# MLP phase: output-tile stores moved from the SP queue to the Activation queue, with SP keeping the x1 reloads

A Trainium2 kernel in raw Bass, reviewed for correctness before it was run.

## The reference

~~~python
import numpy as np
import jax
import jax.numpy as jnp
def _softmax(x, axis=-1):
    return jax.nn.softmax(x, axis=axis)
def _gelu(x):
    return jax.nn.gelu(x, approximate=True)
def _silu(x):
    return jax.nn.silu(x)
def _sigmoid(x):
    return jax.nn.sigmoid(x)
def _layernorm(x, axis=-1, eps=1e-05):
    m = jnp.mean(x, axis=axis, keepdims=True)
    v = jnp.var(x, axis=axis, keepdims=True)
    return (x - m) / jnp.sqrt(v + eps)
def _scatter_add(tgt, idx, src, axis=0):
    return tgt.at[idx].add(src)
def _segment_sum(src, seg, n):
    return jax.ops.segment_sum(src, seg, n)
kernel_name = 'mk_cond_seq_d1_seqx_r2_9217c8'
def setup_inputs(seed: int=0):
    np.random.seed(seed)
    _w = jnp.asarray
    def _rec_inputs():
        import jax
        import jax.numpy as jnp
        _rk = jax.random.key(seed)
        x = 1.648e-05 + 1 * jax.random.normal(jax.random.fold_in(_rk, 1), (2, 2048, 576), jnp.float32)
        _lenS = 2048 - jax.random.randint(jax.random.fold_in(_rk, 7), (2,), 0, max(1, 2048 // 4) + 1, jnp.int32)
        _lenS2 = 2048 - jax.random.randint(jax.random.fold_in(_rk, 8), (2,), 0, max(1, 2048 // 4) + 1, jnp.int32)
        cond_1152 = 0.00914911 + 1.00357 * jax.random.normal(jax.random.fold_in(_rk, 11), (2, 576), jnp.float32)
        return (x, cond_1152)
    x, cond_1152 = _rec_inputs()
    def _L0_cond_setup():
        import jax, jax.numpy as jnp
        import numpy as np
        DIM = 576
        HEADS = 16
        HEAD_DIM = DIM // HEADS
        HIDDEN = int(DIM * 4.0)
        EPS = 1e-12
        def rmsnorm(x, g, d):
            n = jnp.linalg.norm(x, axis=-1, keepdims=True)
            return x / jnp.maximum(n, EPS) * d ** 0.5 * g
        def modulate(x, scale, shift):
            return x * (1.0 + scale[:, None, :]) + shift[:, None, :]
        key = jax.random.key(seed)
        ks = jax.random.split(key, 12)
        B, N = (8, 512)
        s = 0.02
        return {'x': jax.random.normal(ks[0], (B, N, DIM), jnp.float32), 'c': jax.random.normal(ks[1], (B, DIM), jnp.float32), 'g1': jnp.ones((1,), jnp.float32), 'g2': jnp.ones((1,), jnp.float32), 'qkv_w': jax.random.normal(ks[2], (3 * DIM, DIM), jnp.float32) * s, 'qkv_b': jnp.zeros((3 * DIM,), jnp.float32), 'qg': jnp.ones((1,), jnp.float32), 'kg': jnp.ones((1,), jnp.float32), 'proj_w': jax.random.normal(ks[3], (DIM, DIM), jnp.float32) * s, 'proj_b': jnp.zeros((DIM,), jnp.float32), 'fc1_w': jax.random.normal(ks[4], (HIDDEN, DIM), jnp.float32) * s, 'fc1_b': jnp.zeros((HIDDEN,), jnp.float32), 'fc2_w': jax.random.normal(ks[5], (DIM, HIDDEN), jnp.float32) * s, 'fc2_b': jnp.zeros((DIM,), jnp.float32), 'ada_w': jax.random.normal(ks[6], (6 * DIM, DIM), jnp.float32) * s, 'ada_b': jnp.zeros((6 * DIM,), jnp.float32)}
    _L0_cond_all = _L0_cond_setup()
    _L0_cond_in = {k: v for k, v in _L0_cond_all.items() if k in ('g1', 'g2', 'qkv_w', 'qkv_b', 'qg', 'kg', 'proj_w', 'proj_b', 'fc1_w', 'fc1_b', 'fc2_w', 'fc2_b', 'ada_w', 'ada_b')}
    del _L0_cond_all
    return {'x': x, 'cond_1152': cond_1152, 'L0_cond_g1': _L0_cond_in['g1'], 'L0_cond_g2': _L0_cond_in['g2'], 'L0_cond_qkv_w': _L0_cond_in['qkv_w'], 'L0_cond_qkv_b': _L0_cond_in['qkv_b'], 'L0_cond_qg': _L0_cond_in['qg'], 'L0_cond_kg': _L0_cond_in['kg'], 'L0_cond_proj_w': _L0_cond_in['proj_w'], 'L0_cond_proj_b': _L0_cond_in['proj_b'], 'L0_cond_fc1_w': _L0_cond_in['fc1_w'], 'L0_cond_fc1_b': _L0_cond_in['fc1_b'], 'L0_cond_fc2_w': _L0_cond_in['fc2_w'], 'L0_cond_fc2_b': _L0_cond_in['fc2_b'], 'L0_cond_ada_w': _L0_cond_in['ada_w'], 'L0_cond_ada_b': _L0_cond_in['ada_b']}
def reference(x, cond_1152, L0_cond_g1, L0_cond_g2, L0_cond_qkv_w, L0_cond_qkv_b, L0_cond_qg, L0_cond_kg, L0_cond_proj_w, L0_cond_proj_b, L0_cond_fc1_w, L0_cond_fc1_b, L0_cond_fc2_w, L0_cond_fc2_b, L0_cond_ada_w, L0_cond_ada_b):
    import jax
    import jax.numpy as jnp
    def _L0_cond_ref(x, c, g1, g2, qkv_w, qkv_b, qg, kg, proj_w, proj_b, fc1_w, fc1_b, fc2_w, fc2_b, ada_w, ada_b):
        import jax, jax.numpy as jnp
        import numpy as np
        DIM = 576
        HEADS = 16
        HEAD_DIM = DIM // HEADS
        HIDDEN = int(DIM * 4.0)
        EPS = 1e-12
        def rmsnorm(x, g, d):
            n = jnp.linalg.norm(x, axis=-1, keepdims=True)
            return x / jnp.maximum(n, EPS) * d ** 0.5 * g
        def modulate(x, scale, shift):
            return x * (1.0 + scale[:, None, :]) + shift[:, None, :]
        B, N, D = x.shape
        mod = jax.nn.silu(c) @ ada_w.T + ada_b
        shift_msa, scale_msa, gate_msa, shift_mlp, scale_mlp, gate_mlp = jnp.split(mod, 6, axis=-1)
        gate_msa = jnp.tanh(gate_msa)
        gate_mlp = jnp.tanh(gate_mlp)
        h = modulate(rmsnorm(x, g1, D), scale_msa, shift_msa)
        qkv = h @ qkv_w.T + qkv_b
        qkv = qkv.reshape(B, N, 3, HEADS, HEAD_DIM).transpose(2, 0, 3, 1, 4)
        q, k, v = (qkv[0], qkv[1], qkv[2])
        q = rmsnorm(q, qg, HEAD_DIM)
        k = rmsnorm(k, kg, HEAD_DIM)
        q = q * HEAD_DIM ** (-0.5)
        attn = jax.nn.softmax(jnp.einsum('bhqd,bhkd->bhqk', q, k), axis=-1)
        o = jnp.einsum('bhqk,bhkd->bhqd', attn, v)
        o = o.transpose(0, 2, 1, 3).reshape(B, N, D)
        o = o @ proj_w.T + proj_b
        x = x + gate_msa[:, None, :] * o
        h2 = modulate(rmsnorm(x, g2, D), scale_mlp, shift_mlp)
        m = jax.nn.gelu(h2 @ fc1_w.T + fc1_b, approximate=True) @ fc2_w.T + fc2_b
        x = x + gate_mlp[:, None, :] * m
        return x
    x = _L0_cond_ref(x, cond_1152, L0_cond_g1, L0_cond_g2, L0_cond_qkv_w, L0_cond_qkv_b, L0_cond_qg, L0_cond_kg, L0_cond_proj_w, L0_cond_proj_b, L0_cond_fc1_w, L0_cond_fc1_b, L0_cond_fc2_w, L0_cond_fc2_b, L0_cond_ada_w, L0_cond_ada_b)
    return x
_drawn_inputs = setup_inputs
def setup_inputs(seed=0):
    import zlib
    import numpy as np
    out = dict(_drawn_inputs(seed))
    spreads = {'L0_cond_qkv_b': (0.0, 0.588),
     'L0_cond_proj_b': (0.0, 0.285),
     'L0_cond_fc1_b': (0.0, 0.498),
     'L0_cond_fc2_b': (0.0, 0.278),
     'L0_cond_ada_b': (0.0, 0.1)}
    factors = {'L0_cond_qkv_w': 3.176}
    for name, (base, spread) in spreads.items():
        noise = np.random.default_rng([zlib.crc32(name.encode()), seed]).standard_normal(out[name].shape)
        drawn = base * np.exp(spread * noise) if base else spread * noise
        out[name] = jnp.asarray(drawn.astype(out[name].dtype))
    for name, factor in factors.items():
        out[name] = (out[name] * factor).astype(out[name].dtype)
    return out
~~~

## The kernel before

This version passed the check below.

Parts that the change does not touch are left out, as marked.

~~~python
from contextlib import ExitStack
import concourse.bass as bass
import numpy as np
from concourse import mybir
F32 = mybir.dt.float32
F32R = mybir.dt.float32r
ACT = mybir.ActivationFunctionType
ALU = mybir.AluOpType
AX = mybir.AxisListType
P = 128
B, N, D = 2, 2048, 576
H, HD = 16, 36
F = 4 * D
KC = 5
KR = 116
DP = KC * KR
BLK = 512
NIT = N // BLK
TPB = BLK // P
NT = N // P
FC = F // P
PAIRS = H // 2
PW = 3 * 2 * HD
QK = 2 * 2 * HD
PKW = 3 * HD + 2
PKS = 112
VW = 64 + HD + 1
EPS = 1e-12
SHIFT_MSA, SCALE_MSA, GATE_MSA, SHIFT_MLP, SCALE_MLP, GATE_MLP = range(6)
# ... lines 30 to 40 left out
def build(nc, xT, cT, ada, adab, wqkv, qkvb, wp, pb, w1, f1b, w2, f2b, gains, outT):
    qkv_s = nc.dram_tensor("qkv_scratch", (B * NT, P, PAIRS * PW), F32, kind="Internal").ap()
    o_s = nc.dram_tensor("o_scratch", (B * NT, P, D), F32, kind="Internal").ap()
    x1_s = nc.dram_tensor("x1_scratch", (KR, KC, B * N), F32, kind="Internal").ap()
    with ExitStack() as ctx:
        ps = ctx.enter_context(nc.psum_tensor("ps", [P, 8, 512], F32))
        def sb(stack, name, shape, dt=F32):
            return stack.enter_context(nc.sbuf_tensor(name, shape, dt))
# ... lines 49 to 63 left out
        attention_phase(nc, ctx, sb, ps, qkv_s, o_s, w2, ident, bound, bound_hi, w2_hi, w2_lo)
        proj_phase(nc, ctx, sb, ps, o_s, xT, wp, x1_s, ident, mod, gate_b)
        mlp_phase(nc, ctx, sb, ps, x1_s, w1, outT, ones, mod, gate_b, gain, f1b_t, w2_hi, w2_lo)
def qkv_phase(nc, ctx, sb, ps, xT, cT, ada, adab, wqkv, qkvb, pb, f1b, f2b, gains, qkv_s,
              ident, ones, mod, gate_b, gain, qscale, bound, bound_hi, pb_t, f2b_t, f1b_t):
    PIECE = 2 * PW
    NP = PAIRS // 2
    with ExitStack() as st:
        def sem(name):
            return ctx.enter_context(nc.semaphore("a_" + name))
# ... lines 74 to 94 left out
        w_ld, bias_ld = sem("w_ld"), sem("bias_ld")
        x_ld = [sem(f"x_ld{j}") for j in range(2)]
        setup, ident_done, ones_done = sem("setup"), sem("ident_done"), sem("ones_done")
        c_exp, c_one, c_rec, c_silu = sem("c_exp"), sem("c_one"), sem("c_rec"), sem("c_silu")
# ... lines 99 to 108 left out
        MODB, RB = ps[0:KR, 5, :], ps[0:KR, 4, :]
        with nc.Block() as block:
            @block.sync
            def _(sp):
                sp.dma_start(c_t[:], cT).then_inc(c_ld, 16)
                sp.dma_start(adab_t[:], adab).then_inc(small_ld, 16)
                for s in range(2):
                    sp.dma_start(aw[:, s], ada[:, s]).then_inc(aw_ld[s], 16)
                    sp.dma_start(xb[:, s], xT[:, :, s * N:s * N + BLK]).then_inc(x_ld[s], 16)
                for j in range(4):
                    sp.dma_start(gain[:, j:j + 1], gains[j].partition_broadcast(P)).then_inc(gain_ld, 16)
# ... lines 120 to 131 left out
                def body(it, first, last):
                    for r in range(B):
                        for t in range(TPB):
                            tt = TPB * (B * it + r) + t
                            sp.wait_ge(scale_done, tt + 1)
                            sp.dma_start(qkv_s[bass.ds(r * NT + TPB * it + t, 1)].rearrange("a p c -> (a p) c"),
                                         stage[:, t % 2].rearrange("p a c -> p (a c)")).then_inc(st_dma[t % 2], 16)
                        if not last:
                            sp.wait_ge(xr_done, B * it + r + 1)
                            sp.dma_start(xb[:, r], xT[:, :, bass.ds(r * N + BLK * it + BLK, BLK)]).then_inc(x_ld[r], 16)
                iterate(sp, NIT, body)
                for s in range(4, 6):
# ... lines 144 to 153 left out
            def prep_act(act, i, r, part):
                if part == 0:
                    act.wait_ge(x_ld[r], 16 * (i // B + 1) if isinstance(i, int) else 8 * (i - r) + 16)
                    wait(act, hlo_done, i)
                    act.activation(tmp[:], xb[:, r], ACT.Square).then_inc(sq_done, 1)
# ... lines 159 to 357 left out
def attention_phase(nc, ctx, sb, ps, qkv_s, o_s, w2, ident, bound, bound_hi, w2_hi, w2_lo):
    C = NIT
    with ExitStack() as st:
        def sem(name):
            return ctx.enter_context(nc.semaphore("b_" + name))
# ... lines 363 to 383 left out
        TP, OT = ps[0:PKW, 6, :], ps[:, 7, :].rearrange("p (t c) -> p t c", t=TPB)
        NU = B * PAIRS * C
        with nc.Block() as block:
            @block.sync
            def _(sp):
                def load(it, r):
                    sp.dma_start(pair[:, r], qkv_s[r * NT:(r + 1) * NT, :, bass.ds(PW * it, PW)]
                                 .rearrange("t p c -> p t c")).then_inc(pair_ld[r], 16)
                def store(it, r, c):
                    u = C * (B * it + r) + c
                    sp.wait_ge(o_fin, u + 1)
                    sp.dma_start(o_s[r * NT + TPB * c:r * NT + TPB * (c + 1), :, bass.ds(2 * HD * it, 2 * HD)]
                                 .rearrange("t p c -> p t c"),
                                 ofin[:, c % 2].rearrange("p t h d -> p t (h d)")).then_inc(o_dma[c % 2], 16)
# ... lines 398 to 546 left out
            def _(pe):
# ... lines 548 to 586 left out
                def body(it, first, last):
                    for r in range(B):
                        final = last and r == 1
                        for c in range(C):
                            u = C * (B * it + r) + c
                            for kt in range(NT):
# ... lines 593 to 595 left out
                                    scores(r, c, kt + 2, u)
                                elif c + 1 < C:
                                    scores(r, c + 1, kt + 2 - NT, u + 1)
                                elif not final:
                                    scores(1 - r, 0, kt + 2 - NT, u + 1)
                                group, t = divmod(kt, TPB)
                                if group < 2:
                                    if not (final and c == C - 1):
                                        if t == 0:
                                            if group == 0:
                                                pe.wait_ge(q_pack, u + 2)
                                                pe.wait_ge(kT_done, 2 * C + 2 * u if not final else 2 * C + 2 * (NU - C))
                                            pe.wait_ge(qT_done, 2 + 2 * u + group)
                                        turn(qpack, group, t, t == TPB - 1)
                                elif not final:
                                    if t == 0:
                                        if group == 2:
                                            pe.wait_ge(k_pack, u + C + 1)
                                            pe.wait_ge(qT_done, 4 + 2 * u)
                                        else:
                                            pe.wait_ge(kT_done, 2 * C + 2 * u + 1)
                                    turn(kpack, group - 2, t, t == TPB - 1)
                                if kt == 3 and not (first and r == 0 and c == 0):
                                    turn_o(u - 1)
                                if kt == 0:
                                    if c == 0:
                                        pe.wait_ge(v_done, 4 * (B * it + r) + 4)
                                    if not (first and r == 0 and c < 2):
                                        pe.wait_ge(o_evac, u - 1)
                                O = ps[:, 4 + c % 2, :]
                                j = kt % 2
                                pe.matmul(O[0:64], vp[:, r, kt, 0:64], prob[:, j, 0:BLK], start=kt == 0, stop=kt == NT - 1)
                                pe.matmul(O[64:VW], vp[:, r, kt, 64:VW], prob[:, j, BLK:2 * BLK], start=kt == 0,
                                          stop=kt == NT - 1).then_inc(pv_mm, 1)
                iterate(pe, PAIRS, body)
                turn_o(NU - 1)
def proj_phase(nc, ctx, sb, ps, o_s, xT, wp, x1_s, ident, mod, gate_b):
    with ExitStack() as st:
        def sem(name):
            return ctx.enter_context(nc.semaphore("c_" + name))
        ob = sb(st, "ob", [P, B, TPB, DP])
        xb = sb(st, "cxb", [KR, B, KC, BLK])
        wp_raw = sb(st, "wp_raw", [KR, KC, DP])
        wp_hi = sb(st, "wp_hi", [KR, KC, DP], F32R)
        wp_lo = sb(st, "wp_lo", [KR, KC, DP], F32R)
        o_hi = sb(st, "o_hi", [KR, B, KC, BLK], F32R)
        o_lo = sb(st, "o_lo", [KR, B, KC, BLK], F32R)
        gated = sb(st, "gated", [KR, 2, BLK])
        wp_ld = sem("wp_ld")
        o_ld = [sem(f"o_ld{j}") for j in range(B)]
        x_ld = [sem(f"x_ld{j}") for j in range(B)]
        pad_done, whi_done, wlo_done = sem("pad_done"), sem("whi_done"), sem("wlo_done")
        tp, hi_done, lo_done = sem("tp"), sem("hi_done"), sem("lo_done")
        proj_mm, gate_done, x1_done = sem("proj_mm"), sem("gate_done"), sem("x1_done")
        x1_dma = [sem(f"x1_dma{j}") for j in range(B)]
        NB = B * NIT
        with nc.Block() as block:
            @block.sync
            def _(sp):
                sp.dma_start(wp_raw[:], wp).then_inc(wp_ld, 16)
                sp.wait_ge(pad_done, 1)
                def load_o(it, r):
                    sp.dma_start(ob[:, r, :, 0:D], o_s[bass.ds(r * NT + TPB * it, TPB)]
                                 .rearrange("t p c -> p t c")).then_inc(o_ld[r], 16)
                def load_x(it, r):
                    sp.dma_start(xb[:, r], xT[:, :, bass.ds(r * N + BLK * it, BLK)]).then_inc(x_ld[r], 16)
                for r in range(B):
                    load_o(0, r)
                    load_x(0, r)
                def body(it, first, last):
                    for r in range(B):
                        i = B * it + r
                        if not last:
                            sp.wait_ge(tp, KC * (i + 1))
                            load_o(it + 1, r)
                        sp.wait_ge(x1_done, KC * (i + 1))
                        sp.dma_start(x1_s[:, :, bass.ds(r * N + BLK * it, BLK)], xb[:, r]).then_inc(x1_dma[r], 16)
                        if not last:
                            sp.wait_ge(x1_dma[r], 16 * (it + 1))
                            load_x(it + 1, r)
                iterate(sp, NIT, body)
                for r in range(B):
                    sp.wait_ge(x1_dma[r], 16 * NIT)
            @block.scalar
            def _(act):
                act.wait_ge(wp_ld, 16)
                act.activation(wp_hi[:], wp_raw[:], ACT.Copy).then_inc(whi_done, 1)
                def turn_hi(i, r, k):
                    act.wait_ge(tp, KC * i + k + 1)
                    act.activation(o_hi[:, r, k], ps[0:KR, (r + k) % 2, :], ACT.Copy).then_inc(hi_done, 1)
                for k in range(KC):
                    turn_hi(0, 0, k)
                def body(it, first, last):
                    for r in range(B):
                        i = B * it + r
                        for m in range(KC):
                            j = (KC * r + m) % 2
                            act.wait_ge(proj_mm, KC * i + m + 1)
                            if not (first and r == 0 and m < 2):
                                act.wait_ge(x1_done, KC * i + m - 1)
                            act.activation(gated[:, j], ps[0:KR, 2 + j, :], ACT.Identity, bias=gate_b[:, 0, m, r:r + 1],
                                           scale=mod[:, GATE_MSA, m, r:r + 1]).then_inc(gate_done, 1)
                            if not (last and r == 1):
                                turn_hi(i + 1, 1 - r, m)
                iterate(act, NIT, body)
            @block.vector
            def _(dve):
                dve.memset(ob[:, :, :, D:DP], 0.0).then_inc(pad_done, 1)
                dve.wait_ge(whi_done, 1)
                dve.tensor_tensor(wp_lo[:], wp_raw[:], f32(wp_hi[:]), ALU.subtract).then_inc(wlo_done, 1)
                def turn_lo(i, r, k):
                    dve.wait_ge(hi_done, KC * i + k + 1)
                    dve.tensor_tensor(o_lo[:, r, k], ps[0:KR, (r + k) % 2, :], f32(o_hi[:, r, k]),
                                      ALU.subtract).then_inc(lo_done, 1)
                for k in range(KC):
                    turn_lo(0, 0, k)
                def body(it, first, last):
                    for r in range(B):
                        i = B * it + r
                        for m in range(KC):
                            j = (KC * r + m) % 2
                            dve.wait_ge(gate_done, KC * i + m + 1)
                            if m == 0:
                                dve.wait_ge(x_ld[r], 16 * (it + 1))
                            dve.tensor_tensor(xb[:, r, m], xb[:, r, m], gated[:, j], ALU.add).then_inc(x1_done, 1)
                            if not (last and r == 1):
                                turn_lo(i + 1, 1 - r, m)
                iterate(dve, NIT, body)
            @block.tensor
            def _(pe):
                def turn(it, i, r, k, early):
                    if k == 0:
                        pe.wait_ge(o_ld[r], 16 * (it + 1))
                    if not (early and k < 2):
                        pe.wait_ge(lo_done, KC * i + k - 1)
                    for t in range(TPB):
                        mm = pe.transpose(ps[0:KR, (r + k) % 2, t * P:(t + 1) * P],
                                          ob[:, r, t, k * KR:(k + 1) * KR], ident[:])
                    mm.then_inc(tp, 1)
                for k in range(KC):
                    turn(0, 0, 0, k, True)
                pe.wait_ge(wlo_done, 1)
                def body(it, first, last):
                    for r in range(B):
                        i = B * it + r
                        pe.wait_ge(lo_done, KC * (i + 1))
                        for m in range(KC):
                            j = (KC * r + m) % 2
                            if not (first and r == 0 and m < 2):
                                pe.wait_ge(gate_done, KC * i + m - 1)
                            for k in range(KC):
                                for n, (w, a) in enumerate(((wp_hi, o_hi), (wp_lo, o_hi), (wp_hi, o_lo))):
                                    mm = pe.matmul(ps[0:KR, 2 + j, :], w[:, k, m * KR:(m + 1) * KR], a[:, r, k],
                                                   start=k == 0 and n == 0, stop=k == KC - 1 and n == 2)
                            mm.then_inc(proj_mm, 1)
                            if not (last and r == 1):
                                turn(it + r, i + 1, 1 - r, m, False)
                iterate(pe, NIT, body)
def mlp_phase(nc, ctx, sb, ps, x1_s, w1, outT, ones, mod, gate_b, gain, f1b_t, w2_hi, w2_lo):
    K_SS, K_REC, K_H = 6, 7, 10
    with ExitStack() as st:
        def sem(name):
            return ctx.enter_context(nc.semaphore("d_" + name))
        x1 = sb(st, "x1", [KR, B, KC, BLK])
        tmp = sb(st, "dtmp", [KR, KC, BLK])
        rb = sb(st, "drb", [KR, BLK])
        h_hi = sb(st, "dh_hi", [KR, B, KC, BLK], F32R)
        h_lo = sb(st, "dh_lo", [KR, B, KC, BLK], F32R)
        w1_raw = sb(st, "w1_raw", [KR, 2, KC, P])
        w1_hi = sb(st, "w1_hi", [KR, 2, KC, P], F32R)
        w1_lo = sb(st, "w1_lo", [KR, 2, KC, P], F32R)
        act32 = sb(st, "act32", [P, 2, BLK])
        a_hi = sb(st, "a_hi", [P, 2, BLK], F32R)
        a_lo = sb(st, "a_lo", [P, 2, BLK], F32R)
        gated = sb(st, "dgated", [KR, 2, BLK])
        x_ld = [sem(f"x_ld{j}") for j in range(B)]
        w1_ld = [sem(f"w1_ld{j}") for j in range(2)]
        w1hi_done, w1lo_done = sem("w1hi_done"), sem("w1lo_done")
        sq_done, sqhi_done, sqlo_done, ss_done = sem("sq_done"), sem("sqhi_done"), sem("sqlo_done"), sem("ss_done")
        nrm_done, r_max, r_rec, r_done, xr_done = sem("nrm_done"), sem("r_max"), sem("r_rec"), sem("r_done"), sem("xr_done")
        aff_done, hhi_done, hlo_done = sem("aff_done"), sem("hhi_done"), sem("hlo_done")
        fc1_mm, gelu_done, alo_done, fc2_mm = sem("fc1_mm"), sem("gelu_done"), sem("alo_done"), sem("fc2_mm")
        gate_done, out_done = sem("gate_done"), sem("out_done")
        out_dma = [sem(f"out_dma{j}") for j in range(B)]
        NB = B * NIT
        RB = ps[0:KR, 7, :]
        with nc.Block() as block:
            @block.sync
            def _(sp):
                def load_w1(k, slot, count):
                    wait(sp, w1lo_done, count - 1)
                    wait(sp, w1hi_done, count - 1)
                    sp.dma_start(w1_raw[:, slot], w1[k]).then_inc(w1_ld[slot], 16)
                sp.dma_start(x1[:, 0], x1_s[:, :, 0:BLK]).then_inc(x_ld[0], 16)
                load_w1(0, 0, 0)
                load_w1(1, 1, 0)
                sp.dma_start(x1[:, 1], x1_s[:, :, N:N + BLK]).then_inc(x_ld[1], 16)
                def body(it, first, last):
                    for r in range(B):
                        i = B * it + r
                        at = (1 - r) * N + BLK * (it + r - 1)
                        for k in range(FC):
                            if not (last and r == 1 and k + 2 >= FC):
                                load_w1((k + 2) % FC, k % 2, FC * i + k + 2)
                            if k == 3 and not (first and r == 0):
                                sp.wait_ge(x_ld[1], 16)
                                sp.wait_ge(out_done, KC * i)
                                sp.dma_start(outT[:, :, bass.ds(at, BLK)],
                                             x1[:, 1 - r]).then_inc(out_dma[1 - r], 16)
                                if not (last and r == 1):
                                    sp.wait_ge(out_dma[1 - r], 16 * (it + r))
                                    sp.dma_start(x1[:, 1 - r], x1_s[:, :, bass.ds((1 - r) * N + BLK * (it + r), BLK)]
                                                 ).then_inc(x_ld[1 - r], 16)
                iterate(sp, NIT, body)
                sp.wait_ge(out_done, KC * NB)
                sp.dma_start(outT[:, :, 2 * N - BLK:2 * N], x1[:, 1]).then_inc(out_dma[1], 16)
                for r in range(B):
                    sp.wait_ge(out_dma[r], 16 * NIT)
            def act_square(act, it, i, r, m):
                if m == 0:
                    act.wait_ge(x_ld[r], 16 * (it + 1))
                    wait(act, hlo_done, KC * i)
                    wait(act, fc1_mm, FC * (i - 1))
                act.activation(tmp[:, m], x1[:, r, m], ACT.Square).then_inc(sq_done, 1)
                act.activation(h_hi[:, r, m], x1[:, r, m], ACT.Square).then_inc(sqhi_done, 1)
            def act_norm(act, i):
                act.wait_ge(ss_done, i + 1)
                wait(act, xr_done, KC * i)
                act.activation(rb[:], RB, ACT.Sqrt).then_inc(nrm_done, 1)
            def act_h(act, i, r, m):
                act.wait_ge(xr_done, KC * i + m + 1)
                act.activation(tmp[:, m], tmp[:, m], ACT.Identity, bias=mod[:, SHIFT_MLP, m, r:r + 1],
                               scale=mod[:, SCALE_MLP, m, r:r + 1]).then_inc(aff_done, 1)
                act.wait_ge(aff_done, KC * i + m + 1)
                act.activation(h_hi[:, r, m], tmp[:, m], ACT.Copy).then_inc(hhi_done, 1)
            @block.scalar
            def _(act):
                def split_w1(slot, count, it, fours, k):
                    act.wait_ge(w1_ld[slot], 16 * fours)
                    wait(act, fc1_mm, count - 1)
                    act.activation(w1_hi[:, slot], w1_raw[:, slot], ACT.Copy).then_inc(w1hi_done, 1)
                for m in range(KC):
                    act_square(act, 0, 0, 0, m)
                split_w1(0, 0, 0, 1, 0)
                split_w1(1, 1, 0, 1, 1)
                act_norm(act, 0)
                for m in range(KC):
                    act_h(act, 0, 0, m)
                def gelu(i, k, early):
                    j, slot = FC * i + k, k % 2
                    act.wait_ge(fc1_mm, j + 1)
                    if not early:
                        act.wait_ge(alo_done, j - 1)
                    act.activation(act32[:, slot], ps[:, 5 + slot, :], ACT.Gelu_apprx_tanh, bias=f1b_t[:, k:k + 1])
                    if not early:
                        act.wait_ge(fc2_mm, j - 1)
                    act.activation(a_hi[:, slot], ps[:, 5 + slot, :], ACT.Gelu_apprx_tanh,
                                   bias=f1b_t[:, k:k + 1]).then_inc(gelu_done, 1)
                def gates(i, r, early):
                    act.wait_ge(fc2_mm, FC * (i + 1))
                    for m in range(KC):
                        n = KC * i + m
                        if not (early and m < 2):
                            act.wait_ge(out_done, n - 1)
                        act.activation(gated[:, (r + m) % 2], ps[0:KR, m, :], ACT.Identity,
                                       bias=gate_b[:, 1, m, r:r + 1], scale=mod[:, GATE_MLP, m, r:r + 1]).then_inc(gate_done, 1)
                def body(it, first, last):
                    for r in range(B):
                        i = B * it + r
                        more = not (last and r == 1)
                        for k in range(FC):
                            gelu(i, k, first and r == 0 and k < 2)
                            if k == 0 and not (first and r == 0):
                                gates(i - 1, 1 - r, first and r == 1)
                            if more or k + 2 < FC:
                                j = FC * i + k + 2
                                split_w1(k % 2, j, it, FC // 2 * i + k // 2 + 2, k)
                            if more:
                                if 1 <= k < 1 + KC:
                                    act_square(act, it + r, i + 1, 1 - r, k - 1)
                                if k == K_SS:
                                    act_norm(act, i + 1)
                                if K_H <= k < K_H + KC:
                                    act_h(act, i + 1, 1 - r, k - K_H)
                iterate(act, NIT, body)
                gates(NB - 1, 1, False)
            @block.vector
            def _(dve):
                def square_lo(i, r, m):
                    dve.wait_ge(sqhi_done, KC * i + m + 1)
                    dve.tensor_tensor(h_lo[:, r, m], tmp[:, m], f32(h_hi[:, r, m]), ALU.subtract).then_inc(sqlo_done, 1)
                def reciprocal(i, part):
                    half = slice(part * BLK // 2, (part + 1) * BLK // 2)
                    if part == 0:
                        dve.wait_ge(nrm_done, i + 1)
                        dve.tensor_scalar(rb[:], rb[:], EPS, None, ALU.max).then_inc(r_max, 1)
                        dve.wait_ge(r_max, i + 1)
                    dve.reciprocal(rb[:, half], rb[:, half]).then_inc(r_rec, 1)
                    if part == 1:
                        dve.wait_ge(r_rec, 2 * i + 2)
                        dve.tensor_scalar(rb[:], rb[:], float(D) ** 0.5, gain[0:KR, 1:2], ALU.mult, ALU.mult).then_inc(r_done, 1)
                def normed(i, r, m):
                    if m == 0:
                        dve.wait_ge(r_done, i + 1)
                    dve.tensor_tensor(tmp[:, m], x1[:, r, m], rb[:], ALU.mult).then_inc(xr_done, 1)
                def h_low(i, r, m):
                    dve.wait_ge(hhi_done, KC * i + m + 1)
                    dve.tensor_tensor(h_lo[:, r, m], tmp[:, m], f32(h_hi[:, r, m]), ALU.subtract).then_inc(hlo_done, 1)
                def split_w1(slot, count):
                    dve.wait_ge(w1hi_done, count + 1)
                    dve.tensor_tensor(w1_lo[:, slot], w1_raw[:, slot], f32(w1_hi[:, slot]), ALU.subtract).then_inc(w1lo_done, 1)
                for m in range(KC):
                    square_lo(0, 0, m)
                split_w1(0, 0)
                split_w1(1, 1)
                reciprocal(0, 0)
                reciprocal(0, 1)
                for m in range(KC):
                    normed(0, 0, m)
                for m in range(KC):
                    h_low(0, 0, m)
                def add_x1(i, r):
                    for m in range(KC):
                        dve.wait_ge(gate_done, KC * i + m + 1)
                        dve.tensor_tensor(x1[:, r, m], x1[:, r, m], gated[:, (r + m) % 2], ALU.add).then_inc(out_done, 1)
                def body(it, first, last):
                    for r in range(B):
                        i = B * it + r
                        more = not (last and r == 1)
                        for k in range(FC):
                            j, slot = FC * i + k, k % 2
                            dve.wait_ge(gelu_done, j + 1)
                            dve.tensor_tensor(a_lo[:, slot], act32[:, slot], f32(a_hi[:, slot]), ALU.subtract).then_inc(alo_done, 1)
                            if k == 0 and not (first and r == 0):
                                add_x1(i - 1, 1 - r)
                            if more or k + 2 < FC:
                                split_w1(slot, j + 2)
                            if more:
                                if 1 <= k < 1 + KC:
                                    square_lo(i + 1, 1 - r, k - 1)
                                if k in (K_REC, K_REC + 1):
                                    reciprocal(i + 1, k - K_REC)
                                if K_REC + 2 <= k < K_REC + 2 + KC:
                                    normed(i + 1, 1 - r, k - K_REC - 2)
                                if K_H <= k < K_H + KC:
                                    h_low(i + 1, 1 - r, k - K_H)
                iterate(dve, NIT, body)
                add_x1(NB - 1, 1)
            @block.tensor
            def _(pe):
                def sum_squares(i, r):
                    pe.wait_ge(sqlo_done, KC * (i + 1))
                    wait(pe, nrm_done, i)
                    for k in range(KC):
                        for n, part in enumerate((h_hi, h_lo)):
                            mm = pe.matmul(RB, ones[0:KR, 0:KR], part[:, r, k], start=k == 0 and n == 0,
                                           stop=k == KC - 1 and n == 1)
                    mm.then_inc(ss_done, 1)
                def fc1(i, r, k, early):
                    j, slot = FC * i + k, k % 2
                    if k == 0:
                        pe.wait_ge(hlo_done, KC * (i + 1))
                    pe.wait_ge(w1lo_done, j + 1)
                    if not early:
                        pe.wait_ge(gelu_done, j - 1)
                    for c in range(KC):
                        for n, (w, a) in enumerate(((w1_hi, h_hi), (w1_lo, h_hi), (w1_hi, h_lo))):
                            mm = pe.matmul(ps[:, 5 + slot, :], w[:, slot, c], a[:, r, c], start=c == 0 and n == 0,
                                           stop=c == KC - 1 and n == 2)
                    mm.then_inc(fc1_mm, 1)
                sum_squares(0, 0)
                fc1(0, 0, 0, True)
                def body(it, first, last):
                    for r in range(B):
                        i = B * it + r
                        more = not (last and r == 1)
                        for k in range(FC):
                            j, slot = FC * i + k, k % 2
                            if k + 1 < FC:
                                fc1(i, r, k + 1, first and r == 0 and k == 0)
                            elif more:
                                fc1(i + 1, 1 - r, 0, False)
                            if k == K_SS and more:
                                sum_squares(i + 1, 1 - r)
                            pe.wait_ge(alo_done, j + 1)
                            for m in range(KC):
                                if k == 0 and not (first and r == 0):
                                    pe.wait_ge(gate_done, KC * (i - 1) + m + 1)
                                for n, (w, a) in enumerate(((w2_hi, a_hi), (w2_lo, a_hi), (w2_hi, a_lo))):
                                    mm = pe.matmul(ps[0:KR, m, :], w[:, k, m * KR:(m + 1) * KR], a[:, slot],
                                                   start=k == 0 and n == 0, stop=k == FC - 1 and n == 2)
                            mm.then_inc(fc2_mm, 1)
                iterate(pe, NIT, body)
def rows(a, cols):
    out = np.zeros((DP, cols), np.float32)
    out[:D] = a
    return np.ascontiguousarray(out.reshape(KC, KR, cols).transpose(1, 0, 2))
def columns(a):
    out = np.zeros(a.shape[:-1] + (DP,), np.float32)
    out[..., :D] = a
    return out
def by_pair(a):
    return a.reshape((3, PAIRS, 2 * HD) + a.shape[1:]).swapaxes(0, 1).reshape(a.shape)
def kernel(x, cond_1152, L0_cond_g1, L0_cond_g2, L0_cond_qkv_w, L0_cond_qkv_b, L0_cond_qg, L0_cond_kg, L0_cond_proj_w,
           L0_cond_proj_b, L0_cond_fc1_w, L0_cond_fc1_b, L0_cond_fc2_w, L0_cond_fc2_b, L0_cond_ada_w, L0_cond_ada_b):
    import concourse.bacc as bacc
    from concourse.bass_utils import run_bass_kernel_spmd
    n = np.asarray
    ada = columns(n(L0_cond_ada_w).reshape(6, D, D).transpose(0, 2, 1))
    arrays = {
        "xT": rows(n(x).reshape(B * N, D).T, B * N),
        "cT": rows(n(cond_1152).T, B),
        "ada": np.ascontiguousarray(np.stack([rows(a, DP) for a in ada], axis=1)),
        "adab": np.ascontiguousarray(columns(n(L0_cond_ada_b).reshape(6, D)).reshape(6 * KC, KR).T),
        "wqkv": rows(by_pair(n(L0_cond_qkv_w)).T, 3 * D),
        "qkvb": np.ascontiguousarray(by_pair(n(L0_cond_qkv_b))),
        "wp": rows(columns(n(L0_cond_proj_w).T), DP),
        "pb": np.ascontiguousarray(columns(n(L0_cond_proj_b)).reshape(KC, KR).T),
        "w1": np.ascontiguousarray(rows(n(L0_cond_fc1_w).T, F).reshape(KR, KC, FC, P).transpose(2, 0, 1, 3)),
        "f1b": np.ascontiguousarray(n(L0_cond_fc1_b).reshape(FC, P).T),
        "w2": np.ascontiguousarray(columns(n(L0_cond_fc2_w).T).reshape(FC, P, DP).transpose(1, 0, 2)),
        "f2b": np.ascontiguousarray(columns(n(L0_cond_fc2_b)).reshape(KC, KR).T),
        "g1": n(L0_cond_g1), "g2": n(L0_cond_g2), "qg": n(L0_cond_qg), "kg": n(L0_cond_kg),
    }
    nc = bacc.Bacc("TRN2", target_bir_lowering=False, num_devices=1)
    ap = {k: nc.dram_tensor(k, a.shape, F32, kind="ExternalInput").ap() for k, a in arrays.items()}
    outT = nc.dram_tensor("outT", (KR, KC, B * N), F32, kind="ExternalOutput").ap()
    build(nc, ap["xT"], ap["cT"], ap["ada"], ap["adab"], ap["wqkv"], ap["qkvb"], ap["wp"], ap["pb"], ap["w1"], ap["f1b"],
          ap["w2"], ap["f2b"], [ap["g1"], ap["g2"], ap["qg"], ap["kg"]], outT)
    out = run_bass_kernel_spmd(nc, [arrays], core_ids=[0]).results[0]["outT"]
    return np.ascontiguousarray(out.transpose(1, 0, 2).reshape(DP, B * N)[:D].T).reshape(B, N, D)
~~~

## The change

The MLP phase writes each finished 512-column tile of `x1` to `outT` and then reloads that half of the buffer with a later tile. The change issues the store from ScalarE, two chunks into the next tile and after the `out_done` wait, so that SP no longer waits on the residual add before a store. SP keeps the weight stream and the reload, which it orders behind the store through `out_dma`. The last tile's store likewise moves to the end of the ScalarE program.

~~~diff
--- before.py
+++ after.py
@@ -792,24 +792,16 @@
                 sp.dma_start(x1[:, 1], x1_s[:, :, N:N + BLK]).then_inc(x_ld[1], 16)
                 def body(it, first, last):
                     for r in range(B):
                         i = B * it + r
-                        at = (1 - r) * N + BLK * (it + r - 1)
                         for k in range(FC):
                             if not (last and r == 1 and k + 2 >= FC):
                                 load_w1((k + 2) % FC, k % 2, FC * i + k + 2)
-                            if k == 3 and not (first and r == 0):
-                                sp.wait_ge(x_ld[1], 16)
-                                sp.wait_ge(out_done, KC * i)
-                                sp.dma_start(outT[:, :, bass.ds(at, BLK)],
-                                             x1[:, 1 - r]).then_inc(out_dma[1 - r], 16)
-                                if not (last and r == 1):
-                                    sp.wait_ge(out_dma[1 - r], 16 * (it + r))
-                                    sp.dma_start(x1[:, 1 - r], x1_s[:, :, bass.ds((1 - r) * N + BLK * (it + r), BLK)]
-                                                 ).then_inc(x_ld[1 - r], 16)
+                            if k == 3 and not (first and r == 0) and not (last and r == 1):
+                                sp.wait_ge(out_dma[1 - r], 16 * (it + r))
+                                sp.dma_start(x1[:, 1 - r], x1_s[:, :, bass.ds((1 - r) * N + BLK * (it + r), BLK)]
+                                             ).then_inc(x_ld[1 - r], 16)
                 iterate(sp, NIT, body)
-                sp.wait_ge(out_done, KC * NB)
-                sp.dma_start(outT[:, :, 2 * N - BLK:2 * N], x1[:, 1]).then_inc(out_dma[1], 16)
                 for r in range(B):
                     sp.wait_ge(out_dma[r], 16 * NIT)
             def act_square(act, it, i, r, m):
                 if m == 0:
@@ -866,8 +858,12 @@
                         for k in range(FC):
                             gelu(i, k, first and r == 0 and k < 2)
                             if k == 0 and not (first and r == 0):
                                 gates(i - 1, 1 - r, first and r == 1)
+                            if k == 2 and not (first and r == 0):
+                                act.wait_ge(out_done, KC * i)
+                                act.dma_start(outT[:, :, bass.ds((1 - r) * N + BLK * (it + r - 1), BLK)],
+                                              x1[:, 1 - r]).then_inc(out_dma[1 - r], 16)
                             if more or k + 2 < FC:
                                 j = FC * i + k + 2
                                 split_w1(k % 2, j, it, FC // 2 * i + k // 2 + 2, k)
                             if more:
@@ -878,8 +874,10 @@
                                 if K_H <= k < K_H + KC:
                                     act_h(act, i + 1, 1 - r, k - K_H)
                 iterate(act, NIT, body)
                 gates(NB - 1, 1, False)
+                act.wait_ge(out_done, KC * NB)
+                act.dma_start(outT[:, :, 2 * N - BLK:2 * N], x1[:, 1]).then_inc(out_dma[1], 16)
             @block.vector
             def _(dve):
                 def square_lo(i, r, m):
                     dve.wait_ge(sqhi_done, KC * i + m + 1)
~~~

## The check

The check is the build for the chip, then a run in the instruction-level simulator with its race detector on. The run must end, and the outputs must be finite and agree with the reference within bounds. The ways it can end:

A. it passes
B. a data race: two accesses to the same memory (SBUF, PSUM or DRAM) that nothing orders, a PSUM bank conflict among them
C. a semaphore race: a wait that different increments can meet, or an increment or clear that is not ordered with a wait and can change what the wait sees
D. deadlock or hang: instructions wait on each other for ever, whether the build finds the cycle, the simulator stops, or the run times out
E. NaN or inf turns up in an output or on the way
F. wrong values: finite, but they differ from the reference by more than the check allows
G. a read of memory that was never written or still holds another tile's data, or an access out of bounds
H. the build refuses the kernel: no space, an operand or instruction that the hardware rules do not allow, or a check of the builder such as low-precision accumulation
I. the chip stops the program with an error

## The review, before the run

**Least trusted place: the position of the new store in ScalarE's program.** In the old code SP issued both the store and the reload, so ScalarE could block on the reload while SP made progress. Now ScalarE issues the store, so anything ScalarE waits for earlier in the same tile must not depend on it.

Within one `k`, ScalarE's order is `gelu`, `gates` (k = 0), the new store (k = 2), `split_w1`, then `act_square` for `1 <= k < 1 + KC`. So `act_square` with m = 0 runs at k = 1, one chunk before the store. It opens with `act.wait_ge(x_ld[r], 16 * (it + 1))`.

**Trip i = 0** (it = 0, r = 0): at k = 1 the call is `act_square(act, 0, 1, 1, 0)`, which waits for `x_ld[1] >= 16`. The prologue load meets this. No store is due in this trip.

**Trip i = 1** (it = 0, r = 1):
- At k = 1 the call is `act_square(act, 1, 2, 0, 0)`, which waits for `x_ld[0] >= 32`.
- `x_ld[0]` has 16 from the prologue. The second 16 comes only from SP's reload of `x1[:, 0]` at SP's k = 3 of this trip.
- SP guards that reload with `sp.wait_ge(out_dma[1 - r], 16 * (it + r))`, that is `out_dma[0] >= 16`.
- The first increment of `out_dma[0]` comes from ScalarE's `act.dma_start(outT...)` at k = 2 of this trip, behind the blocked wait.

ScalarE waits for SP and SP waits for ScalarE. Nothing else increments either semaphore.

**The other engines stop too** (FC = 18).
- DVE at k = 1 does `a_lo` and `split_w1(1, 21)`, then blocks in `square_lo(2, 0, 0)` on `sqhi_done >= 11`.
- PE gets through `fc1(1, 1, 3)`, since `gelu_done` is 20 and `w1lo_done` is 22. It then blocks at k = 2 on `alo_done >= 21`, because `gelu(1, 2)` never runs.

**Why the old version ran.** SP reaches its k = 3 after `load_w1` with count 23, which needs `w1hi_done` and `w1lo_done` of 22. ScalarE's `split_w1` at k = 1 comes before `act_square`, so both counts are reached. SP could then store and reload while ScalarE waited.

**Checked and found safe:**
- `act.wait_ge(out_done, KC * i)` at k = 2 closes no cycle of its own. DVE's `add_x1` runs at its k = 0 and needs only the `gates` that ScalarE issued at k = 0.
- Store against reload of the same half: the reload waits for the full `out_dma` count. For r = 1 that is store it + 1 of half 0; for r = 0 it is store `it` of half 1.
- Store against the residual add: `out_done >= KC * i` covers all five slices.
- The dropped `sp.wait_ge(x_ld[1], 16)` is implied. Tile 0's `out_done` follows `gelu(1, 0)`, which needs tile 1's `hlo_done`, which needs `act_square` on `x_ld[1]`.
- Totals: each `out_dma` half would get four stores, matching the final `16 * NIT`. The column offsets equal the old `at`, and the tail store is unchanged.
- A plain fp32 DMA from the Activation queue is legal, since ACT is one of the two HWDGE issuers. No shape, dtype, PSUM bank or arithmetic changes.

The stall comes in the second tile, before any new store is issued, so a race or wrong value from the moved DMA has no chance to appear first. Issuing the store before the k = 1 `act_square`, for example after `gates` at k = 0, would break the cycle.

A 2%, B 1%, C 1%, D 94%, E 0%, F 1%, G 0%, H 1%, I 0%

Forecast: D

## The result

The version deadlocked.

~~~text
DeadlockException: Deadlock detected!
simulate(): machine quiescent with 47 timeline(s) still parked — deadlock:
  core 0 I-10599: parked on SemWait { wait: SyncWait { sync_type: semaphore, id: 191, ant_name: Some("d_x_ld0"), wait_mode: sem_ge_imm, wait_value: Some(32), wait_reg: None }, receive_overhead_ns: 4 }
  core 0 I-11906: parked on SemWait { wait: SyncWait { sync_type: semaphore, id: 198, ant_name: Some("d_sqhi_done"), wait_mode: sem_ge_imm, wait_value: Some(11), wait_reg: None }, receive_overhead_ns: 7 }
  core 0 I-11908: parked on DeviceAcquire { device: Engine { engine: DVE, component: WAIT_STAGE }, role: OTHER, parts: DeviceParts { mask: 65535, mode: 0 } }
  core 0 I-11910: parked on DeviceAcquire { device: Engine { engine: DVE, component: WAIT_STAGE }, role: OTHER, parts: DeviceParts { mask: 65535, mode: 0 } }
  core 0 I-11912: parked on DeviceAcquire { device: Engine { engine: DVE, component: WAIT_STAGE }, role: OTHER, parts: DeviceParts { mask: 65535, mode: 0 } }
  core 0 I-11914: parked on DeviceAcquire { device: Engine { engine: DVE, component: WAIT_STAGE }, role: OTHER, parts: DeviceParts { mask: 65535, mode: 0 } }
  core 0 I-11916: parked on DeviceAcquire { device: Engine { engine: DVE, component: WAIT_STAGE }, role: OTHER, parts: DeviceParts { mask: 65535, mode: 0 } }
  core 0 I-11918: parked on DeviceAcquire { device: Engine { engine: DVE, component: WAIT_STAGE }, role: OTHER, parts: DeviceParts { mask: 65535, mode: 0 } }
  core 0 I-11920: parked on DeviceAcquire { device: Engine { engine: DVE, component: WAIT_STAGE }, role: OTHER, parts: DeviceParts { mask: 65535, mode: 0 } }
  core 0 I-11922: parked on DeviceAcquire { device: Engine { engine: DVE, component: WAIT_STAGE }, role: OTHER, parts: DeviceParts { mask: 65535, mode: 0 } }
  core 0 I-11930: parked on DeviceAcquire { device: Engine { engine: DVE, component: ISSUE_QUEUE }, role: OTHER, parts: DeviceParts { mask: 65535, mode: 0 } }
  core 0 I-13317: parked on DeviceAcquire { device: Engine { engine: PE, component: WAIT_STAGE }, role: OTHER, parts: DeviceParts { mask: 65535, mode: 0 } }
  core 0 I-13317: parked on SemWait { wait: SyncWait { sync_type: semaphore, id: 211, ant_name: Some("d_alo_done"), wait_mode: sem_ge_imm, wait_value: Some(21), wait_reg: None }, receive_overhead_ns: 29 }
  core 0 I-13318: parked on DeviceAcquire { device: Engine { engine: PE, component: WAIT_STAGE }, role: OTHER, parts: DeviceParts { mask: 65535, mode: 0 } }
  core 0 I-13319: parked on DeviceAcquire { device: Engine { engi
~~~

## The repair

A later version passed the same check. Against the failing version:

~~~diff
--- before.py
+++ after.py
@@ -746,19 +746,19 @@
                             for k in range(KC):
                                 for n, (w, a) in enumerate(((wp_hi, o_hi), (wp_lo, o_hi), (wp_hi, o_lo))):
                                     mm = pe.matmul(ps[0:KR, 2 + j, :], w[:, k, m * KR:(m + 1) * KR], a[:, r, k],
                                                    start=k == 0 and n == 0, stop=k == KC - 1 and n == 2)
                             mm.then_inc(proj_mm, 1)
                             if not (last and r == 1):
                                 turn(it + r, i + 1, 1 - r, m, False)
                 iterate(pe, NIT, body)
 def mlp_phase(nc, ctx, sb, ps, x1_s, w1, outT, ones, mod, gate_b, gain, f1b_t, w2_hi, w2_lo):
-    K_SS, K_REC, K_H = 6, 7, 10
+    K_SQ, K_SS, K_REC, K_H = 3, 8, 9, 12
     with ExitStack() as st:
         def sem(name):
             return ctx.enter_context(nc.semaphore("d_" + name))
         x1 = sb(st, "x1", [KR, B, KC, BLK])
         tmp = sb(st, "dtmp", [KR, KC, BLK])
         rb = sb(st, "drb", [KR, BLK])
         h_hi = sb(st, "dh_hi", [KR, B, KC, BLK], F32R)
         h_lo = sb(st, "dh_lo", [KR, B, KC, BLK], F32R)
         w1_raw = sb(st, "w1_raw", [KR, 2, KC, P])
@@ -790,19 +790,19 @@
                 load_w1(0, 0, 0)
                 load_w1(1, 1, 0)
                 sp.dma_start(x1[:, 1], x1_s[:, :, N:N + BLK]).then_inc(x_ld[1], 16)
                 def body(it, first, last):
                     for r in range(B):
                         i = B * it + r
                         for k in range(FC):
                             if not (last and r == 1 and k + 2 >= FC):
                                 load_w1((k + 2) % FC, k % 2, FC * i + k + 2)
-                            if k == 3 and not (first and r == 0) and not (last and r == 1):
+                            if k == 1 and not (first and r == 0) and not (last and r == 1):
                                 sp.wait_ge(out_dma[1 - r], 16 * (it + r))
                                 sp.dma_start(x1[:, 1 - r], x1_s[:, :, bass.ds((1 - r) * N + BLK * (it + r), BLK)]
                                              ).then_inc(x_ld[1 - r], 16)
                 iterate(sp, NIT, body)
                 for r in range(B):
                     sp.wait_ge(out_dma[r], 16 * NIT)
             def act_square(act, it, i, r, m):
                 if m == 0:
                     act.wait_ge(x_ld[r], 16 * (it + 1))
@@ -853,28 +853,28 @@
                                        bias=gate_b[:, 1, m, r:r + 1], scale=mod[:, GATE_MLP, m, r:r + 1]).then_inc(gate_done, 1)
                 def body(it, first, last):
                     for r in range(B):
                         i = B * it + r
                         more = not (last and r == 1)
                         for k in range(FC):
                             gelu(i, k, first and r == 0 and k < 2)
                             if k == 0 and not (first and r == 0):
                                 gates(i - 1, 1 - r, first and r == 1)
-                            if k == 2 and not (first and r == 0):
+                            if k == 1 and not (first and r == 0):
                                 act.wait_ge(out_done, KC * i)
                                 act.dma_start(outT[:, :, bass.ds((1 - r) * N + BLK * (it + r - 1), BLK)],
                                               x1[:, 1 - r]).then_inc(out_dma[1 - r], 16)
                             if more or k + 2 < FC:
                                 j = FC * i + k + 2
                                 split_w1(k % 2, j, it, FC // 2 * i + k // 2 + 2, k)
                             if more:
-                                if 1 <= k < 1 + KC:
-                                    act_square(act, it + r, i + 1, 1 - r, k - 1)
+                                if K_SQ <= k < K_SQ + KC:
+                                    act_square(act, it + r, i + 1, 1 - r, k - K_SQ)
                                 if k == K_SS:
                                     act_norm(act, i + 1)
                                 if K_H <= k < K_H + KC:
                                     act_h(act, i + 1, 1 - r, k - K_H)
                 iterate(act, NIT, body)
                 gates(NB - 1, 1, False)
                 act.wait_ge(out_done, KC * NB)
                 act.dma_start(outT[:, :, 2 * N - BLK:2 * N], x1[:, 1]).then_inc(out_dma[1], 16)
             @block.vector
@@ -923,20 +923,20 @@
                         for k in range(FC):
                             j, slot = FC * i + k, k % 2
                             dve.wait_ge(gelu_done, j + 1)
                             dve.tensor_tensor(a_lo[:, slot], act32[:, slot], f32(a_hi[:, slot]), ALU.subtract).then_inc(alo_done, 1)
                             if k == 0 and not (first and r == 0):
                                 add_x1(i - 1, 1 - r)
                             if more or k + 2 < FC:
                                 split_w1(slot, j + 2)
                             if more:
-                                if 1 <= k < 1 + KC:
-                                    square_lo(i + 1, 1 - r, k - 1)
+                                if K_SQ <= k < K_SQ + KC:
+                                    square_lo(i + 1, 1 - r, k - K_SQ)
                                 if k in (K_REC, K_REC + 1):
                                     reciprocal(i + 1, k - K_REC)
                                 if K_REC + 2 <= k < K_REC + 2 + KC:
                                     normed(i + 1, 1 - r, k - K_REC - 2)
                                 if K_H <= k < K_H + KC:
                                     h_low(i + 1, 1 - r, k - K_H)
                 iterate(dve, NIT, body)
                 add_x1(NB - 1, 1)
             @block.tensor
~~~

## Which parts matter

Each of these was run through the same check:

- only the part of the repair at lines 755 to 755 (from `K_SS, K_REC, K_H = 6, 7, 10`) of the failing version: deadlocked, as before
- only the part of the repair at lines 799 to 799 (from `if k == 3 and not (first and r == 0) and not (last and r == 1):`) of the failing version: deadlocked, as before
- only the part of the repair at lines 862 to 862 (from `if k == 2 and not (first and r == 0):`) of the failing version: passed the check

## Why

**The fault.** The change gave the store of a finished `x1` half to ScalarE, but placed it behind a ScalarE wait that can only be met after that store. The two places in ScalarE's loop body are:

- `if k == 2 and not (first and r == 0):`, under which `act.dma_start(outT...)` increments `out_dma[1 - r]`;
- `if 1 <= k < 1 + KC:`, under which `act_square` is called. At m = 0, so at k = 1, it opens with `act.wait_ge(x_ld[r], 16 * (it + 1))`.

**The tile where it stops.** The first tile (it = 0, r = 0) has no store, and its `act_square` needs `x_ld[1] >= 16`, which the prologue load gives. The second tile has it = 0, r = 1, i = 1.

- ScalarE in code order: k = 0 does `gelu`, `gates` and `split_w1`. k = 1 does `gelu`, `split_w1`, then `act_square(act, 1, 2, 0, 0)`, which waits for `x_ld[0] >= 32`. Only after that come k = 2 and the store.
- SP in code order: it streams `w1`, and at k = 3 does `sp.wait_ge(out_dma[1 - r], 16 * (it + r))`, that is `out_dma[0] >= 16`. After that comes the reload of `x1[:, 0]`.

The prologue gave `x_ld[0]` its first 16, and that reload is the only source of the second. The first increment of `out_dma[0]` is ScalarE's store at k = 2. So ScalarE waits for SP's reload, and the reload waits for a store later in ScalarE's own stream.

**The message.** `d_x_ld0` with `wait_value: Some(32)` is this wait; in the MLP phase only `act_square` waits on `x_ld`. DVE's `square_lo(2, 0, 0)` needs `sqhi_done` of 5·2 + 0 + 1 = 11, as printed. PE at i = 1, k = 2 needs `alo_done` of 18 + 2 + 1 = 21, as printed: DVE's k = 2 `a_lo`, which would give it, stands behind the parked `square_lo` and also needs ScalarE's `gelu(1, 2)`, which never runs. Both are victims. SP's own park does not appear in the printed part of the list, so its place follows from the code.

**The repair.** The line that cures it is `if k == 1 and not (first and r == 0):` on the ScalarE store. Run alone, it passed. At k = 1 the store stands before `split_w1` and `act_square` in the body, so it is issued before ScalarE blocks. SP can then pass its `out_dma` wait, even at its old k = 3: the `load_w1` there needs 22 on `w1hi_done` and `w1lo_done`, and the k = 1 splits before the squares supply that. No wait was removed: the store now precedes the wait that depends on it, which breaks the cycle.

**The other lines.**

- Moving SP's reload to k = 1 alone deadlocked. SP still waits for a store that stands behind the blocked `act_square`.
- Changing only the constants to `K_SQ, K_SS, K_REC, K_H = 3, 8, 9, 12` deadlocked. `K_SQ` is unused then and the squares stay at k = 1.
- Moving the squares to `K_SQ` on ScalarE and DVE is not needed for the check. It puts two chunks of work between the store and the wait on the reload. The Trainium skill's DMA page gives each DMA a nearly fixed cost of about 2 µs, so that gap may save time; no timing is shown.

**Not settled.** By reading, moving the squares together with the constants, with the store left at k = 2, would also break the cycle, since the store would then precede the k = 3 wait. That is not run. The later tiles with `more` true hold the same cycle by the same indices, but the run never reached them.

## On a chip

It would hang on a chip as well: the two waits can never be met, whatever the timing. This rests on the code's order and on the Trainium skill's page on debugging hangs, which names unsatisfiable semaphore waits as a cause of kernel hangs, ended by the execution timeout; no chip run is shown.

## The review in hindsight

The review was right, in the letter and in the mechanism. The deciding step was to place the new store in ScalarE's order within a tile: "So `act_square` with m = 0 runs at k = 1, one chunk before the store." It then worked out the second tile with numbers and found `x_ld[0] >= 32` against `out_dma[0] >= 16`.

Its predicted waits for the three engines, 32 on `x_ld[0]`, 11 on `sqhi_done` and 21 on `alo_done`, are the three semaphore waits visible in the printed part of the message. It also explained why the old version ran: SP held both the store and the reload, so ScalarE could block without stopping the store.

Its proposed cure, to issue the store before the k = 1 `act_square`, is the principle that the single-line run confirmed. The example it gave, after `gates` at k = 0, is a different place from the repair's and is not run. No real flaw shows in the parts that the run tests.

## What to carry to other kernels

When a DMA moves from one engine's stream to another, list every wait that precedes it in the new stream and ask whether any of them depends on that DMA's completion, through other engines too. A buffer's store, the reload that waits for the store, and the first reader of the reload form a chain; if one engine both issues the store and does that first read, the store must come earlier in its code. Check it at the first tile that reuses the buffer, since here the tile before it ran on the prologue load alone.
